# A change to a kernel

A Trainium2 kernel in Tile for eight cores. Each change is traced through the code before it is run; then its result is given, and at the end why.

## The reference

~~~python
import numpy as np
import jax
import jax.numpy as jnp
def _softmax(x, axis=-1):
    return jax.nn.softmax(x, axis=axis)
def _gelu(x):
    return jax.nn.gelu(x, approximate=True)
def _silu(x):
    return jax.nn.silu(x)
def _sigmoid(x):
    return jax.nn.sigmoid(x)
def _layernorm(x, axis=-1, eps=1e-05):
    m = jnp.mean(x, axis=axis, keepdims=True)
    v = jnp.var(x, axis=axis, keepdims=True)
    return (x - m) / jnp.sqrt(v + eps)
def _scatter_add(tgt, idx, src, axis=0):
    return tgt.at[idx].add(src)
def _segment_sum(src, seg, n):
    return jax.ops.segment_sum(src, seg, n)
kernel_name = 'mk_seq_preln_d1_jaxref_r8_f7ae14'
def setup_float32(seed: int=0):
    np.random.seed(seed)
    _w = jnp.asarray
    def _L0_attn_setup():
        import jax, jax.numpy as jnp
        import numpy as np
        DIM = 128
        HEADS = 16
        NEG = 10000000000.0
        def split_heads(v, heads):
            b, s, d = v.shape
            hd = d // heads
            v = v.reshape(b, s, hd, heads)
            return jnp.transpose(v, (0, 3, 1, 2))
        def merge_heads(v):
            b, h, s, hd = v.shape
            v = jnp.transpose(v, (0, 2, 3, 1))
            return v.reshape(b, s, h * hd)
        key = jax.random.key(0)
        kx, kq, kk, kv, ko = jax.random.split(key, 5)
        x = jax.random.normal(kx, (2, 256, DIM), dtype=jnp.float32)
        qw = 0.05 * jax.random.normal(kq, (DIM, DIM), dtype=jnp.float32)
        kw = 0.05 * jax.random.normal(kk, (DIM, DIM), dtype=jnp.float32)
        vw = 0.05 * jax.random.normal(kv, (DIM, DIM), dtype=jnp.float32)
        ow = 0.05 * jax.random.normal(ko, (DIM, DIM), dtype=jnp.float32)
        return {'x': x, 'qw': qw, 'kw': kw, 'vw': vw, 'ow': ow}
    _L0_attn_in = _L0_attn_setup()
    def _L0_ffn_setup():
        import jax, jax.numpy as jnp
        import numpy as np
        D_MODEL, D_FF, N_EXPERTS, TOP_K = (128, 512, 8, 2)
        B, S = (2, 256)
        key = jax.random.key(0)
        ks = jax.random.split(key, 7)
        scale = 0.02
        return {'x': jax.random.normal(ks[0], (B, S, D_MODEL), dtype=jnp.float32), 'W1': jax.random.normal(ks[1], (N_EXPERTS, D_MODEL, D_FF), dtype=jnp.float32) * scale, 'b1': jnp.zeros((N_EXPERTS, D_FF), dtype=jnp.float32), 'W2': jax.random.normal(ks[2], (N_EXPERTS, D_FF, D_MODEL), dtype=jnp.float32) * scale, 'b2': jnp.zeros((N_EXPERTS, D_MODEL), dtype=jnp.float32), 'Wg': jax.random.normal(ks[3], (D_MODEL, N_EXPERTS), dtype=jnp.float32) * scale, 'bg': jnp.zeros((N_EXPERTS,), dtype=jnp.float32)}
    _L0_ffn_in = _L0_ffn_setup()
    _d = {'L0_attn_x': _L0_attn_in['x'], 'L0_attn_qw': _L0_attn_in['qw'], 'L0_attn_kw': _L0_attn_in['kw'], 'L0_attn_vw': _L0_attn_in['vw'], 'L0_attn_ow': _L0_attn_in['ow'], 'L0_ffn_W1': _L0_ffn_in['W1'], 'L0_ffn_b1': _L0_ffn_in['b1'], 'L0_ffn_W2': _L0_ffn_in['W2'], 'L0_ffn_b2': _L0_ffn_in['b2'], 'L0_ffn_Wg': _L0_ffn_in['Wg'], 'L0_ffn_bg': _L0_ffn_in['bg']}
    _x0 = _d['L0_attn_x']
    _d['L0_attn_x'] = jax.random.normal(jax.random.fold_in(jax.random.key(0), 1), (4, 512, 128), dtype=_x0.dtype)
    del _x0
    return _d
def reference_float32(L0_attn_x, L0_attn_qw, L0_attn_kw, L0_attn_vw, L0_attn_ow, L0_ffn_W1, L0_ffn_b1, L0_ffn_W2, L0_ffn_b2, L0_ffn_Wg, L0_ffn_bg):
    def _L0_attn_ref(x, qw, kw, vw, ow):
        import jax, jax.numpy as jnp
        import numpy as np
        DIM = 128
        HEADS = 16
        NEG = 10000000000.0
        def split_heads(v, heads):
            b, s, d = v.shape
            hd = d // heads
            v = v.reshape(b, s, hd, heads)
            return jnp.transpose(v, (0, 3, 1, 2))
        def merge_heads(v):
            b, h, s, hd = v.shape
            v = jnp.transpose(v, (0, 2, 3, 1))
            return v.reshape(b, s, h * hd)
        b, s, d = x.shape
        Q = split_heads(x @ qw, HEADS)
        K = split_heads(x @ kw, HEADS)
        V = split_heads(x @ vw, HEADS)
        score = jnp.einsum('bhqd,bhkd->bhqk', Q, K) / jnp.sqrt(jnp.float32(d))
        causal = jnp.tril(jnp.ones((1, 1, s, s), dtype=score.dtype))
        score = score - NEG * (1.0 - causal)
        weights = jax.nn.softmax(score, axis=-1)
        attn = jnp.einsum('bhqk,bhkd->bhqd', weights, V)
        return merge_heads(attn) @ ow
    def _L0_ffn_ref(x, W1, b1, W2, b2, Wg, bg):
        import jax, jax.numpy as jnp
        import numpy as np
        D_MODEL, D_FF, N_EXPERTS, TOP_K = (128, 512, 8, 2)
        B, S = (2, 256)
        Bx, Sx, d = x.shape
        E = W1.shape[0]
        logits = jnp.einsum('bsd,de->bse', x, Wg) + bg
        topk_scores, topk_idx = jax.lax.top_k(logits, TOP_K)
        topk_scores = jax.nn.softmax(topk_scores, axis=-1)
        tokens = x.reshape(-1, d)
        idx_flat = topk_idx.reshape(-1, TOP_K)
        sc_flat = topk_scores.reshape(-1, TOP_K)
        comb = (jax.nn.one_hot(idx_flat, E, dtype=x.dtype) * sc_flat[..., None]).sum(axis=1)
        h = jnp.einsum('td,edf->etf', tokens, W1) + b1[:, None, :]
        even = (jnp.arange(E) % 2 == 0)[:, None, None]
        a = jnp.where(even, jax.nn.gelu(h, approximate=False), jax.nn.silu(h))
        y = jnp.einsum('etf,efd->etd', a, W2) + b2[:, None, :]
        out = jnp.einsum('te,etd->td', comb, y)
        return out.reshape(Bx, Sx, d)
    x = L0_attn_x
    x = x + _L0_attn_ref(_layernorm(x, axis=-1), L0_attn_qw, L0_attn_kw, L0_attn_vw, L0_attn_ow)
    x = x + _L0_ffn_ref(_layernorm(x, axis=-1), L0_ffn_W1, L0_ffn_b1, L0_ffn_W2, L0_ffn_b2, L0_ffn_Wg, L0_ffn_bg)
    return x
_drawn_inputs = setup_float32
def setup_float32(seed=0):
    import zlib
    import numpy as np
    out = dict(_drawn_inputs(seed))
    spreads = {'L0_ffn_b1': (0.0, 0.461), 'L0_ffn_b2': (0.0, 0.1), 'L0_ffn_bg': (0.0, 0.1)}
    factors = {'L0_attn_qw': 8.0, 'L0_attn_kw': 8.0}
    for name, (base, spread) in spreads.items():
        noise = np.random.default_rng([zlib.crc32(name.encode()), seed]).standard_normal(out[name].shape)
        drawn = base * np.exp(spread * noise) if base else spread * noise
        out[name] = jnp.asarray(drawn.astype(out[name].dtype))
    for name, factor in factors.items():
        out[name] = (out[name] * factor).astype(out[name].dtype)
    return out
def setup_inputs():
    return {k: jnp.asarray(v).astype(jnp.bfloat16) for k, v in setup_float32(0).items()}
def reference(**inputs):
    out = reference_float32(**{k: v.astype(jnp.float32) for k, v in inputs.items()})
    return jax.tree.map(lambda v: v.astype(jnp.bfloat16), out)
~~~

## The kernel

This version passes the check below.

~~~python
import contextlib
import numpy as np
import ml_dtypes
import concourse.bass as bass
from concourse import mybir
from concourse.libnrt import (
    PhysicalAddress,
    get_dma_mask_from_physical,
    logical_to_physical_core_id,
)
BF = mybir.dt.bfloat16
F32 = mybir.dt.float32
AF = mybir.ActivationFunctionType
OP = mybir.AluOpType
ET = mybir.EngineType
H, HD, E = 16, 8, 8
EPS = 1e-5
def bc(ap, dim, n):
    shape = list(ap.shape)
    shape[dim] = n
    return ap.broadcast_to(shape)
def input_shard_spec():
    return {"L0_attn_x": (("core_a", "core_b"), None, None)}
def _masks():
    m = np.zeros((2, 128, 64), dtype=np.float32)
    pk = np.arange(64)[:, None]
    pq = np.arange(64)[None, :]
    for own in range(2):
        for kp in range(2):
            keep = (2 * pk + kp) <= (2 * pq + own)
            m[own, kp * 64 : (kp + 1) * 64] = np.where(keep, 3.0e38, 0.0)
    return m.astype(ml_dtypes.bfloat16)
def _masks_q():
    m = np.zeros((2, 128, 2, 128), dtype=np.float32)
    pq = np.arange(128)[:, None]
    for own in range(2):
        for b in range(2):
            for kp in range(2):
                keep = 2 * (64 * b + np.arange(64)[None, :]) + kp <= 2 * pq + own
                m[own, :, b, kp * 64 : (kp + 1) * 64] = np.where(keep, 3.0e38, -3.0e38)
    return m.astype(ml_dtypes.bfloat16)
LO, HI = 1.0e-30, 1.0e30
def _head_mask():
    s = 1.0 / np.sqrt(np.float32(128.0))
    r = np.arange(128)
    m = np.zeros((128, 4), dtype=np.float32)
    m[r, (r % 32) // 8] = s
    return m
def kernel(tc, ins, outs):
    nc = tc.nc
    x = ins["L0_attn_x"]
    out = outs[0]
    mask_d = nc.inline_tensor(_masks(), name="mask_c")
    maskq_d = nc.inline_tensor(_masks_q(), name="maskq_c")
    ident_d = nc.inline_tensor(np.eye(128, dtype=np.float32).astype(ml_dtypes.bfloat16), name="ident_c")
    cst = np.zeros((128, 24), dtype=np.float32)
    cst[:, 0:8] = -np.arange(8, dtype=np.float32) * 2.0 ** -21
    cst[:, 8:16] = np.where(np.arange(8) % 2 == 0, 1.0, 0.5)
    cst[:, 16:20] = _head_mask()
    cst[0:8, 20] = np.where(np.arange(8) % 2 == 0, 1.0, 2.0)
    cst_d = nc.inline_tensor(cst, name="const_c")
    zero_d = nc.inline_tensor(np.zeros((1, 4104), dtype=ml_dtypes.bfloat16), name="zero_c")
    with contextlib.ExitStack() as es:
        sb = es.enter_context(tc.sbuf_pool(name="sb", bufs=1))
        ps = es.enter_context(tc.psum_pool(name="ps", bufs=3))
        pm = es.enter_context(tc.psum_pool(name="pm", bufs=2))
        _body(tc, nc, ins, x, out, (mask_d, maskq_d), ident_d, cst_d, zero_d, es, sb, ps, pm)
def _body(tc, nc, ins, x, out, masks_d, ident_d, cst_d, zero_d, es, sb, ps, pm):
    es.enter_context(tc.manual_schedule(engines={ET.PE, ET.Activation, ET.DVE, ET.Pool, ET.SP}))
    mask_d, maskq_d = masks_d
    V_, S_, G_, T_, Y_ = nc.vector, nc.scalar, nc.gpsimd, nc.tensor, nc.sync
    turn = [0]
    def stile(shape, dt, name):
        turn[0] += 1
        return ps.tile(shape, dt, name=name, offset=4096 * ((turn[0] - 1) % 3), bufs=1)
    x_all = [sb.tile([128, 2, 128], BF, name=f"x_all{j}") for j in range(2)]
    xv = x[0].rearrange("(j p r) d -> j p r d", j=2, p=128, r=2)
    wk = sb.tile([128, 128], BF, name="wk")
    wq = sb.tile([128, 128], BF, name="wq")
    wv = sb.tile([128, 128], BF, name="wv")
    wo = sb.tile([128, 128], BF, name="wo")
    ident = sb.tile([128, 128], BF, name="ident")
    cg = sb.tile([128, 24], F32, name="cg")
    mask = sb.tile([128, 64], BF, name="mask")
    maskq = sb.tile([128, 256], BF, name="maskq")
    x_own = sb.tile([128, 2, 128], BF, name="x_own")
    w1 = sb.tile([128, E, 512], BF, name="w1")
    w1b = sb.tile([128, E, 512], BF, name="w1b")
    wg = sb.tile([128, 8], BF, name="wg")
    wgb = sb.tile([128, 8], BF, name="wgb")
    w2 = sb.tile([128, E, 4, 128], BF, name="w2")
    b2 = sb.tile([128, E, 128], BF, name="b2")
    b2e = sb.tile([8, 128], BF, name="b2e")
    b2o = sb.tile([128, 128], BF, name="b2o")
    b2x = sb.tile([128, 4, 128], BF, name="b2x")
    w1v = ins["L0_ffn_W1"][:, :, :].rearrange("e d f -> d e f")
    hm = cg[:, 16:20]
    Y_.dma_start(out=x_all[0][:], in_=xv[0])
    S_.dma_start(out=x_all[1][:], in_=xv[1])
    G_.dma_start(out=ident[:], in_=ident_d[:])
    Y_.dma_start(out=wk[:], in_=ins["L0_attn_kw"][:, :])
    S_.dma_start(out=wq[:], in_=ins["L0_attn_qw"][:, :])
    G_.dma_start(out=cg[:], in_=cst_d[:])
    S_.preload_act_table_set("natural_log_exp_and_others")
    par64 = (T_.partition_id() % 2) * 64
    Y_.dma_start(out=wv[:], in_=ins["L0_attn_vw"][:, :])
    G_.dma_start(out=wg[1:128, :], in_=ins["L0_ffn_Wg"][1:128, :])
    G_.dma_start(out=wg[0:1, :], in_=ins["L0_ffn_bg"][:].rearrange("(o e) -> o e", o=1))
    G_.memset(wgb[0:1, :], 0.0)
    G_.dma_start(out=wgb[1:128, :], in_=bc(ins["L0_ffn_Wg"][0:1, :], 0, 127))
    par_s = Y_.partition_id() % 2
    Y_.dma_start(out=mask[:], in_=mask_d[bass.ds(par_s, 1)].rearrange("o p q -> (o p) q"))
    xo = x[0].rearrange("(j p r) d -> r p j d", j=2, p=128, r=2)
    def big(hlf):
        e4 = slice(1 - hlf, 8, 2)
        Y_.dma_start(out=w1[1:128, e4, :], in_=w1v[1:128, e4, :])
        Y_.dma_start(out=w1b[1:128, e4, :], in_=bc(w1v[0:1, e4, :], 0, 127))
    def late_loads():
        Y_.dma_start(out=b2[0:1], in_=ins["L0_ffn_b2"][:, :].rearrange("(o e) d -> o e d", o=1))
        Y_.dma_start(out=w1[0:1, :, :], in_=ins["L0_ffn_b1"][:, :].rearrange("(o e) f -> o e f", o=1))
        Y_.dma_start(out=w1b[0:1, :, :], in_=zero_d[:, 0:4096].rearrange("o (e f) -> o e f", e=8))
        big(0)
        Y_.dma_start(out=b2e[:], in_=ins["L0_ffn_b2"][:, :])
        Y_.dma_start(out=x_own[:], in_=xo[bass.ds(par_s, 1)].rearrange("o p j d -> (o p) j d"))
        Y_.dma_start(out=wo[:], in_=ins["L0_attn_ow"][:, :])
        big(1)
        Y_.dma_start(out=w2[:], in_=ins["L0_ffn_W2"][:, :, :].rearrange("e (p f) d -> p e f d", f=4))
        Y_.dma_start(out=maskq[:], in_=maskq_d[bass.ds(par_s, 1)].rearrange("o q b k -> (o q) (b k)"))
    warm = sb.tile([128, 512], BF, name="warm")
    KT = sb.tile([128, 4, 128], BF, name="KT")
    combb = sb.tile([128, 128], BF, name="combb")
    V = sb.tile([128, 4, H, 9], BF, name="V")
    P0 = [sb.tile([128, 4, 256], BF, name=f"P0_{r}") for r in range(4)]
    P1 = [sb.tile([128, 2, 512], BF, name=f"P1_{r}") for r in range(8)]
    G = sb.tile([128, 4, 2, 2, 128], BF, name="G")
    xn2 = [sb.tile([128, 128], BF, name=f"xn2_{j}") for j in range(2)]
    ones = sb.tile([128, 1], BF, name="ones")
    epsc = sb.tile([128, 1], F32, name="epsc")
    mh = sb.tile([128, 1], F32, name="mh")
    V_.memset(warm[:], 0.0)
    V_.memset(epsc[:], EPS)
    V_.memset(mh[:], -0.5)
    wps = stile([128, 2, 512], F32, "wps")
    def dummy(n, cols=512):
        for _ in range(n):
            T_.matmul(wps[:, 0, 0:cols], warm[:, 0:128], warm[:, 0:cols], start=True, stop=True)
    dummy(5)
    for t in P0 + P1:
        V_.memset(t[:, :, 0:64], 0.0)
    V_.memset(V[:, :, :, 8:9], 1.0)
    for j in range(2):
        V_.memset(xn2[j][:, 0:1], 1.0)
    V_.memset(b2[:], 0.0)
    V_.memset(ones[:], 1.0)
    late_loads()
    xT = sb.tile([128, 4, 128], BF, name="xT")
    Qx = [sb.tile([128, 4, 128], BF, name=f"Qx{j}") for j in range(2)]
    wq_p = sb.tile([128, 128], BF, name="wqp")
    wk_p = sb.tile([128, 128], BF, name="wkp")
    wv_p = wv[:].rearrange("k (d h) -> k h d", h=H)
    mv = [sb.tile([128, 2, 2], F32, name=f"mv{j}") for j in range(2)]
    rs = [sb.tile([128, 2, 1], F32, name=f"rs{j}") for j in range(2)]
    xn = [sb.tile([128, 2, 128], BF, name=f"xn{j}") for j in range(2)]
    def stats(j):
        st = sb.tile([128, 2, 6], F32, name=f"st{j}")
        for r in range(2):
            V_.bn_stats(st[:, r, :], x_all[j][:, r, :])
        for r in range(2):
            V_.bn_aggr(mv[j][:, r, :], st[:, r, :])
        for r in (slice(0, 1), slice(1, 2)) if j == 0 else (slice(0, 2),):
            S_.activation(rs[j][:, r], mv[j][:, r, 1:2], AF.Ln, bias=epsc[:], scale=1.0)
        for r in (slice(0, 1), slice(1, 2)) if j == 0 else (slice(0, 2),):
            S_.activation(rs[j][:, r], rs[j][:, r], AF.Exp, scale=-0.5)
    def norm(j, r, eng=V_):
        eng.tensor_scalar(xn[j][:, r, :], x_all[j][:, r, :], mv[j][:, r, 0:1], rs[j][:, r, :], OP.subtract, OP.mult)
    def trans(j):
        pt_ = stile([128, 2048], BF, "pt")
        pt = pt_[:, 0:256].rearrange("p (r q) -> p r q", r=2)
        for r in range(2):
            T_.transpose(pt[:, r, :], xn[j][:, r, :], ident[:])
        return pt
    def xt_evac(j, pt):
        V_.tensor_copy(
            xT[:, 2 * j : 2 * j + 2, :].rearrange("d b (r q) -> d r b q", r=2),
            pt.rearrange("d r (b q) -> d r b q", b=2),
        )
    def kq_mm(j):
        if j == 0:
            pq = pm.tile([128, 512], F32, name="pq", tag="m")[:]
            pk = pm.tile([128, 512], F32, name="pk", tag="m")[:]
        else:
            pkq = pm.tile([128, 512], F32, name="pkq", tag="m")
            pk, pq = pkq[:, 0:256], pkq[:, 256:384]
        T_.matmul(pq[:, 0:128], wq_p[:], xT[:, 2 * j : 2 * j + 2, bass.ds(par64, 64)])
        T_.matmul(pk[:, 0:256], wk_p[:], xT[:, 2 * j : 2 * j + 2, :])
        return pk, pq
    def k_evac(eng, j, pk):
        eng(KT[:, 2 * j : 2 * j + 2, :], pk[:, 0:256].rearrange("p (b k) -> p b k", b=2))
    def q_evac(j, pq, i0, n):
        V_.tensor_tensor(
            Qx[j][:, i0 : i0 + n, :],
            bc(pq[:, 0:128].unsqueeze(1), 1, n),
            bc(hm[:, i0 : i0 + n].unsqueeze(2), 2, 128),
            OP.mult,
        )
    def v_mm(j):
        pv = pm.tile([128, 2, 128], F32, name="pv", tag="m")
        for b in range(2):
            T_.matmul(pv[:, b, :], xT[:, 2 * j + b, :], wv_p)
        return pv
    def v_evac(j, pv):
        V_.tensor_copy(
            V[:, 2 * j : 2 * j + 2, :, 0:8].rearrange("k b h d -> k (b h) d"),
            pv[:].rearrange("k b (h d) -> k (b h) d", d=8),
        )
    attn = [sb.tile([128, 128], BF, name=f"attn{j}") for j in range(2)]
    rounds = [(0, gp, ip) for ip in range(2) for gp in range(2)] + [(1, gp, i) for i in range(4) for gp in range(2)]
    O = [None, None]
    m1 = mask[:].unsqueeze(1)
    def S1(dst, g, i, j, blk, q0):
        T_.matmul(
            dst,
            KT[32 * g : 32 * g + 32, blk, :],
            Qx[j][32 * g : 32 * g + 32, i, q0:128],
            start=True,
            stop=True,
            skip_group_check=True,
        )
    def S(r):
        j, _, ip = rounds[r]
        s = [stile([128, 2, 512], F32, "s") for _ in range(2)]
        if j == 0:
            for i2 in range(2):
                for blk, c0, q0, n in ((0, 64, 0, 128), (1, 0, 64, 64)):
                    for g in range(4):
                        c = 192 * i2 + c0
                        S1(s[g // 2][:, g % 2, c : c + n], g, 2 * ip + i2, 0, blk, q0)
        else:
            for blk, c0, q0, n in ((3, 0, 64, 64), (2, 64, 0, 128), (0, 192, 0, 128), (1, 320, 0, 128)):
                for g in range(4):
                    S1(s[g // 2][:, g % 2, c0 : c0 + n], g, ip, 1, blk, q0)
        return s
    def ex(r, s):
        j = rounds[r][0]
        if j == 0:
            S_.activation(
                P0[r][:].rearrange("k (g i) c -> k g i c", g=2)[:, :, :, 64:256],
                s[:, :, 0:384].rearrange("k g (i c) -> k g i c", i=2),
                AF.Exp,
            )
        else:
            S_.activation(P1[r - 4][:, :, 64:512], s[:, :, 0:448], AF.Exp)
    def mk(r):
        t, n = (P0[r], 4) if r < 4 else (P1[r - 4], 2)
        dv = t[:, :, 64:192].rearrange("k h (s q) -> k h s q", s=2)
        V_.tensor_tensor(dv, dv, bc(bc(m1.unsqueeze(1), 1, n), 2, 2), OP.min)
    def PV(r):
        j, gp, ip = rounds[r]
        if O[j] is None:
            O[j] = pm.tile([128, H, 9], F32, name="O", tag="m")
        if j == 0:
            todo = [((2 * gp + gg) * 4 + 2 * ip + i2, P0[r][:, gg * 2 + i2, :], ((0, 128), (1, 0)))
                    for gg in range(2) for i2 in range(2)]
        else:
            todo = [((2 * gp + gg) * 4 + ip, P1[r - 4][:, gg, :], ((0, 256), (1, 384), (2, 128), (3, 0)))
                    for gg in range(2)]
        for hh, p, blks in todo:
            for n, (blk, c) in enumerate(blks):
                T_.matmul(O[j][:, hh, :], p[:, c : c + 128], V[:, blk, hh, :],
                          start=(n == 0), stop=(n == len(blks) - 1))
    rc = [sb.tile([128, H, 1], F32, name=f"rc{j}") for j in range(2)]
    def fin_a(j):
        V_.reciprocal(rc[j][:], O[j][:, :, 8:9])
    def fin_b(j):
        V_.tensor_tensor(
            attn[j][:].rearrange("q (d h) -> q h d", h=H), O[j][:, :, 0:8], bc(rc[j][:], 2, 8), OP.mult
        )
    x1 = [sb.tile([128, 128], F32, name=f"x1_{j}") for j in range(2)]
    xn2T = [sb.tile([128, 128], BF, name=f"xn2T{j}") for j in range(2)]
    comb = [sb.tile([128, 8], F32, name=f"comb{j}") for j in range(2)]
    atS = [sb.tile([128, 128], BF, name=f"atS{j}") for j in range(2)]
    mv2 = [sb.tile([128, 2], F32, name=f"mv2{j}") for j in range(2)]
    rs2 = [sb.tile([128, 1], F32, name=f"rs2{j}") for j in range(2)]
    def small(j, shape, dt, name):
        return pm.tile(shape, dt, name=name, tag="m")
    def mid_t(j):
        at = small(j, [128, 128], BF, "at")
        T_.transpose(at[:], attn[j][:], ident[:])
        return lambda: V_.tensor_copy(atS[j][:], at[:])
    pos = [None, None]
    def mid_p(j):
        pos[j] = small(j, [128, 160], F32, "po")
        T_.matmul(pos[j][:, 0:128], atS[j][:], wo[:])
    def mid_o(j):
        po = pos[j][:, 0:128]
        V_.tensor_tensor(x1[j][:], po, x_own[:, j, :], OP.add)
        st = sb.tile([128, 6], F32, name=f"st2{j}")
        V_.bn_stats(st[:], x1[j][:])
        V_.bn_aggr(mv2[j][:], st[:])
        V_.tensor_scalar(rs2[j][:], mv2[j][:, 1:2], EPS, None, OP.add)
        if not j:
            mid_r(j)
    def mid_r(j):
        G_.tensor_tensor(rs2[j][:], rs2[j][:], mh[:], OP.pow)
    def mid_n(j):
        V_.tensor_scalar(xn2[j][:, 1:128], x1[j][:, 1:128], mv2[j][:, 0:1], rs2[j][:], OP.subtract, OP.mult)
    xts = [None, None]
    def mid_xt(j):
        xts[j] = small(j, [128, 128], BF, "xt")
        T_.transpose(xts[j][:], xn2[j][:], ident[:])
    def mid_xe(j):
        V_.tensor_copy(xn2T[j][:], xts[j][:])
    def mid_x(j):
        mid_xt(j)
        mid_xe(j)
    L = [sb.tile([128, 8], F32, name=f"L{j}") for j in range(2)]
    t8 = [sb.tile([128, 8], F32, name=f"t8{j}") for j in range(2)]
    gb = [sb.tile([128, 1], F32, name=f"gb{j}") for j in range(2)]
    th = [sb.tile([128, 8], F32, name=f"th{j}") for j in range(2)]
    gps = [None, None]
    def gate_mm(j):
        gps[j] = small(j, [128, 40], F32, "gp")
        T_.matmul(gps[j][:, 0:8], xn2T[j][:], wg[:])
    def gate_l(j):
        V_.tensor_tensor(L[j][:], gps[j][:, 0:8], cg[:, 0:8], OP.add)
    def gate_a(j):
        V_.max(t8[j][:], L[j][:])
        G_.tensor_scalar(gb[j][:], t8[j][:, 0:1], t8[j][:, 1:2], -0.5, OP.add, OP.mult)
    def gate_t(j):
        S_.activation(th[j][:], L[j][:], AF.Tanh, bias=gb[j][:], scale=1.0)
    cT = sb.tile([128, 128], BF, name="cT")
    cmb = [sb.tile([128, 8], F32, name=f"cm{j}") for j in range(2)]
    def gate_c(j, doubled):
        c = cmb[j]
        G_.tensor_scalar(c[:], L[j][:], t8[j][:, 1:2], 0.5, OP.is_ge, OP.mult)
        if doubled:
            G_.tensor_tensor(c[:], c[:], cg[:, 8:16], OP.mult)
    def gate_u(j):
        u = sb.tile([128, 8], F32, name=f"cu{j}")
        G_.tensor_scalar(u[:], th[j][:], 1.0, None, OP.add)
        G_.tensor_tensor(comb[j][:], u[:], cmb[j][:], OP.mult)
        if j:
            G_.tensor_tensor(combb[:, 0:8], u[:], cmb[j][:], OP.mult)
    def gate_b(j, doubled):
        gate_c(j, doubled)
        gate_u(j)
    ok = [sb.tile([128, 2, H], BF, name=f"ok{j}") for j in range(2)]
    okc = sb.tile([128, 2 * H], BF, name="okc")
    cnt = sb.tile([1, 1], mybir.dt.int32, name="cnt")
    def ok_rows(j):
        r = rc[j][:].rearrange("q h o -> q (h o)")
        G_.tensor_scalar(ok[j][:, 0], r, 1.0 / HI, None, OP.is_gt)
        G_.tensor_scalar(ok[j][:, 1], r, 1.0 / LO, None, OP.is_lt)
        G_.tensor_tensor(okc[:, j * H : (j + 1) * H], ok[j][:, 0], ok[j][:, 1], OP.mult)
    def ok_count(dst):
        T_.matmul(dst, ones[:], okc[:], start=True, stop=True, skip_group_check=True)
    def ok_sum(dst):
        with nc.allow_low_precision(reason="a count of at most 4096"):
            V_.reduce_sum(out=cnt[:], in_=dst, axis=mybir.AxisListType.X)
    def load_ok(engines):
        return nc.values_load(
            cnt[0:1, 0:1], engines=engines, skip_runtime_bounds_check_because="it is only compared, never an address"
        )
    def attn_max(j):
        O[j] = pm.tile([128, H, 9], F32, name="O", tag="m")
        nb = 2 + 2 * j
        for hh in range(H):
            g, i = hh // 4, hh % 4
            sq = stile([128, 2, 512], F32, "sq")[:, 0, 0 : nb * 128]
            T_.matmul(sq, Qx[j][32 * g : 32 * g + 32, i, :], KT[32 * g : 32 * g + 32, 0:nb, :])
            sm = sb.tile([128, 512], F32, name="sm", tag="sm", bufs=2)[:, 0 : nb * 128]
            n0 = 256 * j
            if j:
                V_.tensor_copy(sm[:, 0:n0], sq[:, 0:n0])
            V_.tensor_tensor(sm[:, n0 : n0 + 256], sq[:, n0 : n0 + 256], maskq[:], OP.min)
            mx = sb.tile([128, 1], F32, name="mx", tag="mx", bufs=2)
            V_.reduce_max(out=mx[:], in_=sm, axis=mybir.AxisListType.X)
            V_.tensor_scalar(mx[:], mx[:], -1.0, None, OP.mult)
            pr = sb.tile([128, 512], BF, name="pr", tag="pr", bufs=2)
            S_.activation(pr[:, 0 : nb * 128], sm, AF.Exp, bias=mx[:])
            pT = stile([128, 2048], BF, "pT")
            for b in range(nb):
                T_.transpose(pT[:, b * 128 : (b + 1) * 128], pr[:, b * 128 : (b + 1) * 128], ident[:])
            pS = sb.tile([128, 512], BF, name="pS", tag="pS", bufs=2)
            V_.tensor_copy(pS[:, 0 : nb * 128], pT[:, 0 : nb * 128])
            for b in range(nb):
                T_.matmul(O[j][:, hh, :], pS[:, b * 128 : (b + 1) * 128], V[:, b, hh, :],
                          start=(b == 0), stop=(b == nb - 1))
    res = [sb.tile([128, 128], BF, name=f"res{j}") for j in range(2)]
    def h_new():
        return stile([128, 2, 4, 128], F32, "h")
    def h1_mm(j, h, ei, e):
        for f in range(4):
            T_.matmul(h[:, ei, f, :], w1[:, e, f::4], xn2T[j][:])
    def h_mm(j, es_):
        h = h_new()
        for ei, e in enumerate(es_):
            h1_mm(j, h, ei, e)
        return h
    def gelu(h, k, n):
        a = sb.tile([128, n, 4, 128], BF, name="ag", tag=f"ag{n}", bufs=6)
        S_.activation(a[:], h[:, k : k + n], AF.Gelu)
        return a
    def silu_t(h):
        a = sb.tile([128, 2, 4, 128], BF, name="at", tag="at", bufs=2)
        S_.activation(a[:], h[:], AF.Silu)
        return a
    def tanh(h, k):
        t = sb.tile([128, 4, 128], BF, name="t", tag="t", bufs=4)
        S_.activation(t[:], h[:, k], AF.Tanh, scale=0.5)
        return t
    def silu(t, h, k):
        a = sb.tile([128, 4, 128], BF, name="as", tag="as", bufs=8)
        V_.scalar_tensor_tensor(a[:], t[:], 1.0, h[:, k], OP.add, OP.mult)
        return a
    def y_new(bank=None):
        if bank is None:
            return pm.tile([128, 4, 128], F32, name="y", tag="m")
        return ps.tile([128, 4, 128], F32, name="yb", offset=2048 * bank, bufs=1)
    def y_bank(j, es_, doubled=False, bank=None, bias=True):
        y = y_new(bank)
        if bias:
            y_b2(j, y, es_, 0, doubled)
        return y
    def y_b2(j, y, es_, k, doubled=False):
        n = len(es_)
        b = b2x[:, es_[0] // 2 : es_[0] // 2 + n, :] if doubled else b2[:, es_[0] : es_[-1] + 1 : 2, :]
        T_.matmul(y[:, k : k + n, :], xn2T[j][:], b, start=True, stop=False, skip_group_check=True)
    def y_mm(y, a, e, start=False):
        for f in range(4):
            T_.matmul(y, a[:, f, :], w2[:, e, f, :], start=(start and f == 0), stop=(f == 3), skip_group_check=True)
    def y_acc(j, y, k, e, src, dst):
        if src is None:
            V_.tensor_scalar(dst[:], y[:, k, :], comb[j][:, e : e + 1], None, OP.mult)
        else:
            V_.scalar_tensor_tensor(dst[:], y[:, k, :], comb[j][:, e : e + 1], src[:], OP.mult, OP.add)
    prods = []
    def y_prod(j, y, es_):
        p = sb.tile([128, 4, 128], F32, name=f"p{len(prods)}")
        st = es_[1] - es_[0]
        cm = comb[j][:, es_[0] : es_[-1] + 1 : st]
        V_.tensor_tensor(p[:], y[:], bc(cm.unsqueeze(2), 2, 128), OP.mult)
        prods.append(p)
        return p
    def y_prod_act(j, y, es_):
        p = sb.tile([128, 4, 128], F32, name=f"p{len(prods)}")
        for k, e in enumerate(es_):
            S_.activation(p[:, k], y[:, k], AF.Copy, scale=comb[j][:, e : e + 1])
        prods.append(p)
        return p
    def p0_add(a, b):
        G_.tensor_tensor(a, a, b, OP.add)
    def wsub(e, eng=G_):
        eng.tensor_tensor(w1[:, e, :], w1[:, e, :], w1b[:, e, :], OP.subtract)
    stats(0)
    G_.tensor_copy(wk_p[:].rearrange("k (h d) -> k h d", h=H), wk[:].rearrange("k (d h) -> k h d", h=H))
    G_.tensor_copy(wq_p[:].rearrange("k (h d) -> k h d", h=H), wq[:].rearrange("k (d h) -> k h d", h=H))
    G_.memset(G[:], 0.0)
    G_.memset(b2x[:], 0.0)
    G_.memset(b2o[:], 0.0)
    G_.memset(combb[:], 0.0)
    cc = es.enter_context(tc.collective(replica_groups=[list(range(8))], shared_outs=[G[:]], sems=2))
    G_.tensor_tensor(wg[:], wg[:], wgb[:], OP.subtract)
    for e in (1, 3, 5):
        wsub(e)
    stats(1)
    norm(0, 0)
    norm(0, 1)
    pt0 = [pm.tile([128, 1024], BF, name="pt0", tag="m")[:, 0:128], stile([128, 2048], BF, "pt0")[:, 0:128]]
    for r in range(2):
        T_.transpose(pt0[r], xn[0][:, r, :], ident[:])
    norm(1, 0)
    for r, copy in ((0, S_.copy), (1, V_.tensor_copy)):
        copy(xT[:, 0:2, 64 * r : 64 * r + 64], pt0[r].rearrange("d (b q) -> d b q", b=2))
    dummy(1)
    pk0, pq0 = kq_mm(0)
    norm(1, 1)
    k_evac(S_.copy, 0, pk0)
    q_evac(0, pq0, 0, 1)
    q_evac(0, pq0, 1, 1)
    pt1 = trans(1)
    s = {}
    s[0], s[1] = S(0)
    xt_evac(1, pt1)
    pv0 = v_mm(0)
    q_evac(0, pq0, 2, 2)
    ex(0, s[0])
    v_evac(0, pv0)
    pk1, pq1 = kq_mm(1)
    mk(0)
    ex(1, s[1])
    s[2], s[3] = S(2)
    PV(0)
    k_evac(V_.tensor_copy, 1, pk1)
    q_evac(1, pq1, 0, 2)
    mk(1)
    ex(2, s[2])
    ex(3, s[3])
    s[4], s[5] = S(4)
    PV(1)
    mk(2)
    PV(2)
    q_evac(1, pq1, 2, 2)
    mk(3)
    pv1 = v_mm(1)
    PV(3)
    v_evac(1, pv1)
    fin_a(0)
    fin_b(0)
    ex(4, s[4])
    mk(4)
    ex(5, s[5])
    s[6], s[7] = S(6)
    e_at = mid_t(0)
    PV(4)
    e_at()
    mk(5)
    ex(6, s[6])
    mk(6)
    mid_p(0)
    s[8], s[9] = S(8)
    PV(5)
    mid_o(0)
    wsub(7)
    wsub(0)
    wsub(2)
    ok_rows(0)
    ex(7, s[7])
    PV(6)
    mk(7)
    ex(8, s[8])
    s[10], s[11] = S(10)
    PV(7)
    mk(8)
    mid_n(0)
    ex(9, s[9])
    mid_xt(0)
    mk(9)
    V_.tensor_scalar(b2o[0:8], b2e[:], cg[0:8, 20:21], None, OP.mult)
    PV(8)
    mid_xe(0)
    gate_mm(0)
    hA = h_new()
    h1_mm(0, hA, 0, 1)
    PV(9)
    h1_mm(0, hA, 1, 3)
    ex(10, s[10])
    mk(10)
    PV(10)
    wsub(4, V_)
    ex(11, s[11])
    mk(11)
    PV(11)
    wsub(6, V_)
    hB = h_mm(0, (5, 7))
    fin_a(1)
    gate_l(0)
    fin_b(1)
    gate_a(0)
    ok_rows(1)
    a13 = silu_t(hA)
    e_at = mid_t(1)
    hC = h_new()
    h1_mm(0, hC, 0, 0)
    e_at()
    a57 = silu_t(hB)
    gate_t(0)
    gate_c(0, False)
    mid_p(1)
    h1_mm(0, hC, 1, 2)
    y0a = y_bank(0, (1, 3, 5, 7))
    y_mm(y0a[:, 0], a13[:, 0], 1)
    y_mm(y0a[:, 1], a13[:, 1], 3)
    mid_o(1)
    mid_r(1)
    gate_u(0)
    hD = h_mm(0, (4, 6))
    a0 = gelu(hC, 0, 1)
    a2 = gelu(hC, 1, 1)
    y_mm(y0a[:, 2], a57[:, 0], 5)
    y_mm(y0a[:, 3], a57[:, 1], 7)
    mid_n(1)
    a46 = gelu(hD, 0, 2)
    mid_x(1)
    p0a = y_prod(0, y0a, (1, 3, 5, 7))
    def h1(e, bank):
        h = ps.tile([128, 1, 4, 128], F32, name=f"h{e}", offset=2048 * bank, bufs=1)
        h1_mm(1, h, 0, e)
        return h
    p0b = sb.tile([128, 4, 128], F32, name="p0b")
    def prod2(y, k, e0):
        cm = comb[0][:, e0 : e0 + 3 : 2]
        V_.tensor_tensor(p0b[:, k : k + 2], y[:, k : k + 2], bc(cm.unsqueeze(2), 2, 128), OP.mult)
    def y_pair(y, e0):
        p = sb.tile([128, 2, 128], BF, name=f"pp{e0}")
        cm = comb[1][:, e0 : e0 + 3 : 2]
        V_.tensor_tensor(p[:], y[:, 0:2], bc(cm.unsqueeze(2), 2, 128), OP.mult)
        return p
    def y_one(y, e, eng):
        p = sb.tile([128, 1, 128], BF, name=f"po{e}")
        c = comb[1][:, e : e + 1]
        if eng is S_:
            S_.activation(p[:, 0], y, AF.Copy, scale=c)
        else:
            V_.tensor_scalar(p[:, 0], y, c, None, OP.mult)
        return p
    h = {}
    y0b = y_bank(0, (0, 2, 4, 6), bank=3)
    y_mm(y0b[:, 0], a0[:, 0], 0)
    h[1] = h1(1, 2)
    h[3] = h1(3, 4)
    gate_mm(1)
    ok_count(gps[1][0:1, 8:40])
    t1 = tanh(h[1], 0)
    gate_l(1)
    y_mm(y0b[:, 1], a2[:, 0], 2)
    h[5] = h1(5, 5)
    h[7] = h1(7, 0)
    p0_add(p0a[:, 0:2], p0a[:, 2:4])
    gate_a(1)
    ok_sum(gps[1][0:1, 8:40])
    prod2(y0b, 0, 0)
    gate_c(1, True)
    t3 = tanh(h[3], 0)
    gate_t(1)
    a1 = silu(t1, h[1], 0)
    t5 = tanh(h[5], 0)
    t7 = tanh(h[7], 0)
    p0_add(p0a[:, 0], x1[0][:])
    gate_u(1)
    p0_add(p0a[:, 0:2], p0b[:, 0:2])
    h[0] = h1(0, 1)
    y_mm(y0b[:, 2], a46[:, 0], 4)
    y_mm(y0b[:, 3], a46[:, 1], 6)
    a3 = silu(t3, h[3], 0)
    prod2(y0b, 2, 4)
    p0_add(p0a[:, 0:2], p0b[:, 2:4])
    G_.tensor_tensor(res[0][:], p0a[:, 0], p0a[:, 1], OP.add)
    h[2] = h1(2, 2)
    a5 = silu(t5, h[5], 0)
    g0 = gelu(h[0], 0, 1)
    y13 = y_bank(1, (1, 3), bias=False)
    y_mm(y13[:, 0], a1, 1, True)
    h[4] = h1(4, 4)
    y_mm(y13[:, 1], a3, 3, True)
    h[6] = h1(6, 3)
    R = small(1, [128, 512], F32, "R")
    def r_sum(p, first, last):
        m = p.shape[1]
        for n in range(m):
            T_.matmul(R[:, 0:128], ident[:], p[:, n], start=(first and n == 0), stop=(last and n == m - 1),
                      skip_group_check=True)
    T_.matmul(R[:, 128:256], combb[:], ident[:], start=True, stop=True, skip_group_check=True)
    a7 = silu(t7, h[7], 0)
    g2 = gelu(h[2], 0, 1)
    g4 = gelu(h[4], 0, 1)
    g6 = gelu(h[6], 0, 1)
    p13 = y_pair(y13, 1)
    V_.tensor_copy(cT[:], R[:, 128:256])
    y02 = y_bank(1, (0, 2), bank=1, bias=False)
    y5 = y_bank(1, (5,), bank=5, bias=False)
    y7 = y_bank(1, (7,), bank=0, bias=False)
    y_mm(y02[:, 0], g0[:, 0], 0, True)
    y_mm(y5[:, 0], a5, 5, True)
    y_mm(y02[:, 1], g2[:, 0], 2, True)
    y_mm(y7[:, 0], a7, 7, True)
    p02 = y_pair(y02, 0)
    p5 = y_one(y5[:, 0], 5, V_)
    p7 = y_one(y7[:, 0], 7, S_)
    y4 = y_bank(1, (4,), bank=2, bias=False)
    y_mm(y4[:, 0], g4[:, 0], 4, True)
    y6 = y_bank(1, (6,), bank=4, bias=False)
    y_mm(y6[:, 0], g6[:, 0], 6, True)
    p4 = y_one(y4[:, 0], 4, S_)
    r_sum(p13, True, False)
    T_.matmul(R[:, 0:128], cT[:], b2o[:], start=False, stop=False, skip_group_check=True)
    r_sum(p02, False, False)
    r_sum(p7, False, False)
    r_sum(p5, False, False)
    r_sum(p4, False, True)
    cA = sb.tile([128, 128], F32, name="cA")
    n_ok = load_ok([ET.PE, ET.Activation, ET.DVE, ET.Pool])
    y_acc(1, y6, 0, 6, x1[1], cA)
    V_.tensor_tensor(res[1][:], R[:, 0:128], cA[:], OP.add)
    with tc.If(n_ok < 4096, preferred_fallthrough_block=False):
        wf = small(0, [128, 512], F32, "wf")
        for _ in range(12):
            T_.matmul(wf[:], warm[:, 0:128], warm[:])
        V_.tensor_scalar(b2x[0:1], b2[0:1, 1::2, :], 2.0, None, OP.mult)
        for j in range(2):
            attn_max(j)
            fin_a(j)
            fin_b(j)
        for j in range(2):
            mid_t(j)()
            mid_p(j)
            mid_o(j)
            if j:
                mid_r(j)
            mid_n(j)
            mid_x(j)
            gate_mm(j)
            gate_l(j)
            gate_a(j)
            gate_t(j)
            gate_b(j, True)
            acc = x1[j]
            for ep in range(4):
                es_ = (ep // 2 * 4 + ep % 2, ep // 2 * 4 + ep % 2 + 2)
                h = h_mm(j, es_)
                if es_[0] % 2:
                    a = [silu(tanh(h, k), h, k)[:] for k in range(2)]
                else:
                    ag = gelu(h, 0, 2)
                    a = [ag[:, k] for k in range(2)]
                y = y_bank(j, es_, es_[0] % 2 == 1)
                for k in range(2):
                    y_mm(y[:, k], a[k], es_[k])
                for k in range(2):
                    d = sb.tile([128, 128], F32, name="fa", tag="fa", bufs=3)
                    y_acc(j, y, k, es_[k], acc, d)
                    acc = d
            G_.tensor_copy(res[j][:], acc[:])
    for arm in tc.SwitchCoreId([ET.Pool], n=512):
        rank = arm.logical % 8
        tgt = logical_to_physical_core_id(arm.logical - rank, arm.node_id_4, trn_type="TRN2")
        dmask = get_dma_mask_from_physical(arm.pa.phys, tgt)
        engs = [k for k in range(16) if dmask >> k & 1][:8]
        dmask = sum(1 << k for k in engs)
        pa = PhysicalAddress.from_phys(tgt, node_id=arm.node_id_4)
        for j in range(2):
            cc.remote_dma(
                G[:, rank // 2, j, rank % 2, :],
                res[j][:],
                remote_sem=cc.sems[j],
                pid=pa.pnc,
                routing_id=pa.rid,
                dma_engine_mask=dmask,
            )
        if rank == 0:
            for j in range(2):
                cc.wait_inc(cc.sems[j], 64, acquire=[G[:, :, j, :, :]])
    ov = out[:, :, :].rearrange("b (j p r) d -> j p b r d", j=2, p=128, r=2)
    for j in range(2):
        Y_.dma_start(out=ov[j], in_=G[:, :, j, :, :])
~~~

## The check

Each version is built for the chip and then run in the instruction-level simulator with its race detector on. The run must end, and the outputs must be finite and agree with the reference within bounds. A version can fail by a data race, a semaphore race, a deadlock, NaN or inf, wrong values, a read of memory that it has not written, or a refusal by the build. The simulator fills memory that was never written with NaN and refuses most reads of bytes that still belong to an earlier tile. Tile gives a tile its slot at its first write; tiles of one tag take their slots in the order in which the code first writes them, while other ready work may be reordered; a deadlock over slots is found when the kernel is built.

## Change 1, to the kernel above

~~~diff
--- before.py
+++ after.py
@@ -29,15 +29,27 @@
         for kp in range(2):
             keep = (2 * pk + kp) <= (2 * pq + own)
             m[own, kp * 64 : (kp + 1) * 64] = np.where(keep, 3.0e38, 0.0)
-    return m.astype(ml_dtypes.bfloat16)
+    return m
+def _masks_1():
+    m = np.zeros((2, 128, 3, 32), dtype=np.float32)
+    row = np.arange(128)[:, None]
+    pk, kp = row // 64 * 32 + row % 32, row // 32 % 2
+    pq = np.arange(32)[None, :]
+    for own in range(2):
+        up = np.where(2 * pk + kp <= 2 * (32 + pq) + own, 3.0e38, 0.0)
+        lo = np.where(2 * (row % 32) + kp <= 2 * pq + own, 3.0e38, 0.0)
+        m[own, :, 0], m[own, :, 1], m[own, :, 2] = up, up, lo
+    return np.concatenate([_masks(), m.reshape(2, 128, 96)], axis=2).astype(ml_dtypes.bfloat16)
 def _masks_q():
-    m = np.zeros((2, 128, 2, 128), dtype=np.float32)
+    m = np.zeros((2, 128, 2, 2, 128), dtype=np.float32)
     pq = np.arange(128)[:, None]
+    k = np.arange(128)[None, :]
+    order = ((k % 64, k // 64), (k // 64 * 32 + k % 32, k // 32 % 2))
     for own in range(2):
-        for b in range(2):
-            for kp in range(2):
-                keep = 2 * (64 * b + np.arange(64)[None, :]) + kp <= 2 * pq + own
-                m[own, :, b, kp * 64 : (kp + 1) * 64] = np.where(keep, 3.0e38, -3.0e38)
+        for j, (pk, kp) in enumerate(order):
+            for b in range(2):
+                keep = 2 * (64 * b + pk) + kp <= 2 * pq + own
+                m[own, :, j, b] = np.where(keep, 3.0e38, -3.0e38)
     return m.astype(ml_dtypes.bfloat16)
 LO, HI = 1.0e-30, 1.0e30
 def _head_mask():
@@ -50,7 +62,7 @@
     nc = tc.nc
     x = ins["L0_attn_x"]
     out = outs[0]
-    mask_d = nc.inline_tensor(_masks(), name="mask_c")
+    mask_d = nc.inline_tensor(_masks_1(), name="mask_c")
     maskq_d = nc.inline_tensor(_masks_q(), name="maskq_c")
     ident_d = nc.inline_tensor(np.eye(128, dtype=np.float32).astype(ml_dtypes.bfloat16), name="ident_c")
     cst = np.zeros((128, 24), dtype=np.float32)
@@ -81,8 +93,8 @@
     wo = sb.tile([128, 128], BF, name="wo")
     ident = sb.tile([128, 128], BF, name="ident")
     cg = sb.tile([128, 24], F32, name="cg")
-    mask = sb.tile([128, 64], BF, name="mask")
-    maskq = sb.tile([128, 256], BF, name="maskq")
+    mask = sb.tile([128, 160], BF, name="mask")
+    maskq = sb.tile([128, 2, 256], BF, name="maskq")
     x_own = sb.tile([128, 2, 128], BF, name="x_own")
     w1 = sb.tile([128, E, 512], BF, name="w1")
     w1b = sb.tile([128, E, 512], BF, name="w1b")
@@ -102,7 +114,7 @@
     S_.dma_start(out=wq[:], in_=ins["L0_attn_qw"][:, :])
     G_.dma_start(out=cg[:], in_=cst_d[:])
     S_.preload_act_table_set("natural_log_exp_and_others")
-    par64 = (T_.partition_id() % 2) * 64
+    par = T_.partition_id() % 2
     Y_.dma_start(out=wv[:], in_=ins["L0_attn_vw"][:, :])
     G_.dma_start(out=wg[1:128, :], in_=ins["L0_ffn_Wg"][1:128, :])
     G_.dma_start(out=wg[0:1, :], in_=ins["L0_ffn_bg"][:].rearrange("(o e) -> o e", o=1))
@@ -125,13 +137,16 @@
         Y_.dma_start(out=wo[:], in_=ins["L0_attn_ow"][:, :])
         big(1)
         Y_.dma_start(out=w2[:], in_=ins["L0_ffn_W2"][:, :, :].rearrange("e (p f) d -> p e f d", f=4))
-        Y_.dma_start(out=maskq[:], in_=maskq_d[bass.ds(par_s, 1)].rearrange("o q b k -> (o q) (b k)"))
+        Y_.dma_start(out=maskq[:], in_=maskq_d[bass.ds(par_s, 1)].rearrange("o q j b k -> (o q) j (b k)"))
     warm = sb.tile([128, 512], BF, name="warm")
     KT = sb.tile([128, 4, 128], BF, name="KT")
     combb = sb.tile([128, 128], BF, name="combb")
     V = sb.tile([128, 4, H, 9], BF, name="V")
     P0 = [sb.tile([128, 4, 256], BF, name=f"P0_{r}") for r in range(4)]
-    P1 = [sb.tile([128, 2, 512], BF, name=f"P1_{r}") for r in range(8)]
+    P1 = [sb.tile([128, 2, 448], BF, name=f"P1_{r}") for r in range(8)]
+    D1 = [sb.tile([128, 2, 320], BF, name=f"D1_{r}") for r in range(4)]
+    KX = sb.tile([128, 2, 2, 128], BF, name="KX")
+    VX = sb.tile([128, 4, 4, 18], BF, name="VX")
     G = sb.tile([128, 4, 2, 2, 128], BF, name="G")
     xn2 = [sb.tile([128, 128], BF, name=f"xn2_{j}") for j in range(2)]
     ones = sb.tile([128, 1], BF, name="ones")
@@ -145,8 +160,10 @@
         for _ in range(n):
             T_.matmul(wps[:, 0, 0:cols], warm[:, 0:128], warm[:, 0:cols], start=True, stop=True)
     dummy(5)
-    for t in P0 + P1:
+    for t in P0:
         V_.memset(t[:, :, 0:64], 0.0)
+    for t in P1:
+        V_.memset(t[:, :, 0:32], 0.0)
     V_.memset(V[:, :, :, 8:9], 1.0)
     for j in range(2):
         V_.memset(xn2[j][:, 0:1], 1.0)
@@ -179,10 +196,10 @@
         for r in range(2):
             T_.transpose(pt[:, r, :], xn[j][:, r, :], ident[:])
         return pt
-    def xt_evac(j, pt):
+    def xt_evac(pt):
         V_.tensor_copy(
-            xT[:, 2 * j : 2 * j + 2, :].rearrange("d b (r q) -> d r b q", r=2),
-            pt.rearrange("d r (b q) -> d r b q", b=2),
+            xT[:, 2:4, :].rearrange("d b (h r q) -> d r (b h) q", h=2, r=2),
+            pt.rearrange("d r (c q) -> d r c q", c=4),
         )
     def kq_mm(j):
         if j == 0:
@@ -191,7 +208,11 @@
         else:
             pkq = pm.tile([128, 512], F32, name="pkq", tag="m")
             pk, pq = pkq[:, 0:256], pkq[:, 256:384]
-        T_.matmul(pq[:, 0:128], wq_p[:], xT[:, 2 * j : 2 * j + 2, bass.ds(par64, 64)])
+        if j == 0:
+            own = xT[:, 0:2, bass.ds(par * 64, 64)]
+        else:
+            own = xT[:, 2:4, :].rearrange("d b (h w) -> d (b h) w", h=2)[:, :, bass.ds(par * 32, 32)]
+        T_.matmul(pq[:, 0:128], wq_p[:], own)
         T_.matmul(pk[:, 0:256], wk_p[:], xT[:, 2 * j : 2 * j + 2, :])
         return pk, pq
     def k_evac(eng, j, pk):
@@ -204,19 +225,35 @@
             OP.mult,
         )
     def v_mm(j):
-        pv = pm.tile([128, 2, 128], F32, name="pv", tag="m")
+        pv = pm.tile([128, 4, 128], F32, name="pv", tag="m")
         for b in range(2):
             T_.matmul(pv[:, b, :], xT[:, 2 * j + b, :], wv_p)
+        if j:
+            for b in range(2):
+                T_.matmul(pv[:, 2 + b, :], xT[:].rearrange("d b k -> d (b k)")[:, 128 * b + 192 : 128 * b + 320], wv_p)
         return pv
     def v_evac(j, pv):
         V_.tensor_copy(
             V[:, 2 * j : 2 * j + 2, :, 0:8].rearrange("k b h d -> k (b h) d"),
-            pv[:].rearrange("k b (h d) -> k (b h) d", d=8),
+            pv[:, 0:2, :].rearrange("k b (h d) -> k (b h) d", d=8),
         )
+        if j:
+            for n in range(2):
+                k = slice(64 * n, 64 * n + 64)
+                V_.tensor_copy(
+                    VX[k, :, :, 9 * n : 9 * n + 8],
+                    pv[k, 2 * n : 2 * n + 2, :].rearrange("k b (c n i d) -> k (b c) n i d", c=2, n=2, d=8)[:, :, n],
+                )
+    def kx():
+        for g in range(4):
+            k = slice(32 * g, 32 * g + 32)
+            V_.tensor_copy(KX[k, g // 2, :, 64 * (g % 2) : 64 * (g % 2) + 64], KT[k, 2:4, 0:64])
     attn = [sb.tile([128, 128], BF, name=f"attn{j}") for j in range(2)]
     rounds = [(0, gp, ip) for ip in range(2) for gp in range(2)] + [(1, gp, i) for i in range(4) for gp in range(2)]
     O = [None, None]
-    m1 = mask[:].unsqueeze(1)
+    m1 = mask[:, 0:64].unsqueeze(1)
+    mU = mask[:, 64:96].unsqueeze(1)
+    mBP = mask[:, 96:160].rearrange("k (s q) -> k s q", s=2).unsqueeze(1)
     def S1(dst, g, i, j, blk, q0):
         T_.matmul(
             dst,
@@ -236,9 +273,13 @@
                         c = 192 * i2 + c0
                         S1(s[g // 2][:, g % 2, c : c + n], g, 2 * ip + i2, 0, blk, q0)
         else:
-            for blk, c0, q0, n in ((3, 0, 64, 64), (2, 64, 0, 128), (0, 192, 0, 128), (1, 320, 0, 128)):
+            for blk, c0, q0, n in ((2, 0, 32, 96), (0, 96, 0, 128), (1, 224, 0, 128), (3, 352, 96, 32)):
                 for g in range(4):
                     S1(s[g // 2][:, g % 2, c0 : c0 + n], g, ip, 1, blk, q0)
+            for c in range(2):
+                for b in range(2):
+                    T_.matmul(s[c][:, b, 384:416], KX[:, c, b, :], Qx[1][:, ip, 64 * b : 64 * b + 32],
+                              start=True, stop=True, skip_group_check=True)
         return s
     def ex(r, s):
         j = rounds[r][0]
@@ -249,11 +290,20 @@
                 AF.Exp,
             )
         else:
-            S_.activation(P1[r - 4][:, :, 64:512], s[:, :, 0:448], AF.Exp)
+            S_.activation(P1[r - 4][:, :, 32:448], s[:, :, 0:416], AF.Exp)
     def mk(r):
-        t, n = (P0[r], 4) if r < 4 else (P1[r - 4], 2)
-        dv = t[:, :, 64:192].rearrange("k h (s q) -> k h s q", s=2)
-        V_.tensor_tensor(dv, dv, bc(bc(m1.unsqueeze(1), 1, n), 2, 2), OP.min)
+        if r < 4:
+            dv = P0[r][:, :, 64:192].rearrange("k h (s q) -> k h s q", s=2)
+            V_.tensor_tensor(dv, dv, bc(bc(m1.unsqueeze(1), 1, 4), 2, 2), OP.min)
+        else:
+            t, d = P1[r - 4], D1[r % 4]
+            V_.tensor_tensor(
+                d[:, :, 96:288].rearrange("k n (s q) -> k n s q", s=2)[:, :, :, 0:32],
+                t[:, :, 384:448].rearrange("k n (s q) -> k n s q", s=2),
+                bc(mBP, 1, 2),
+                OP.min,
+            )
+            V_.tensor_tensor(t[:, :, 32:64], t[:, :, 32:64], bc(mU, 1, 2), OP.min)
     def PV(r):
         j, gp, ip = rounds[r]
         if O[j] is None:
@@ -262,8 +312,20 @@
             todo = [((2 * gp + gg) * 4 + 2 * ip + i2, P0[r][:, gg * 2 + i2, :], ((0, 128), (1, 0)))
                     for gg in range(2) for i2 in range(2)]
         else:
-            todo = [((2 * gp + gg) * 4 + ip, P1[r - 4][:, gg, :], ((0, 256), (1, 384), (2, 128), (3, 0)))
-                    for gg in range(2)]
+            d = D1[r % 4]
+            todo = []
+            for gg in range(2):
+                t = P1[r - 4][:, gg]
+                for n, (blk, st) in enumerate(
+                    ((0, t[:, 128:256]), (1, t[:, 256:384]), (3, d[:, gg, 0:128]), (2, t[:, 0:128]))
+                ):
+                    hh = (2 * gp + gg) * 4 + ip
+                    T_.matmul(O[1][:, hh, :], st, V[:, blk, hh, :], start=(n == 0 and gg == 0), stop=False,
+                              skip_group_check=True)
+            for b in range(2):
+                hh = 8 * gp + ip
+                T_.matmul(O[1][:, hh : hh + 5 : 4, :], d[:, b, 192 - 64 * b : 320 - 64 * b], VX[:, 2 * b + gp, ip, :],
+                          start=False, stop=(b == 1), skip_group_check=True)
         for hh, p, blks in todo:
             for n, (blk, c) in enumerate(blks):
                 T_.matmul(O[j][:, hh, :], p[:, c : c + 128], V[:, blk, hh, :],
@@ -372,7 +434,7 @@
             n0 = 256 * j
             if j:
                 V_.tensor_copy(sm[:, 0:n0], sq[:, 0:n0])
-            V_.tensor_tensor(sm[:, n0 : n0 + 256], sq[:, n0 : n0 + 256], maskq[:], OP.min)
+            V_.tensor_tensor(sm[:, n0 : n0 + 256], sq[:, n0 : n0 + 256], maskq[:, j], OP.min)
             mx = sb.tile([128, 1], F32, name="mx", tag="mx", bufs=2)
             V_.reduce_max(out=mx[:], in_=sm, axis=mybir.AxisListType.X)
             V_.tensor_scalar(mx[:], mx[:], -1.0, None, OP.mult)
@@ -455,7 +517,13 @@
     stats(0)
     G_.tensor_copy(wk_p[:].rearrange("k (h d) -> k h d", h=H), wk[:].rearrange("k (d h) -> k h d", h=H))
     G_.tensor_copy(wq_p[:].rearrange("k (h d) -> k h d", h=H), wq[:].rearrange("k (d h) -> k h d", h=H))
+    G_.memset(KX[:], 0.0)
     G_.memset(G[:], 0.0)
+    G_.memset(VX[:], 0.0)
+    G_.memset(VX[0:64, :, :, 8:9], 1.0)
+    G_.memset(VX[64:128, :, :, 17:18], 1.0)
+    for t in D1:
+        G_.memset(t[:], 0.0)
     G_.memset(b2x[:], 0.0)
     G_.memset(b2o[:], 0.0)
     G_.memset(combb[:], 0.0)
@@ -481,7 +549,7 @@
     pt1 = trans(1)
     s = {}
     s[0], s[1] = S(0)
-    xt_evac(1, pt1)
+    xt_evac(pt1)
     pv0 = v_mm(0)
     q_evac(0, pq0, 2, 2)
     ex(0, s[0])
@@ -493,6 +561,7 @@
     PV(0)
     k_evac(V_.tensor_copy, 1, pk1)
     q_evac(1, pq1, 0, 2)
+    kx()
     mk(1)
     ex(2, s[2])
     ex(3, s[3])
~~~

### Trace

1. The diff, in order.
 - `_masks` returns float32. New `_masks_1` appends 96 columns (`up`, `up`, `lo`). `_masks_q` gains a j axis.
 - `mask` becomes [128,160] and `maskq` [128,2,256], with their DMAs.
 - `par64` becomes `par`, scaled where used.
 - `P1` narrows to 448 columns. `D1` (4 tiles), `KX` and `VX` are new.
 - `xt_evac` and the j=1 query operand take a 32-pair interleave.
 - `v_mm` gives `pv` four slices; `v_evac(1)` also fills `VX`; `kx()` fills `KX`.
 - S, ex, mk and PV of j=1 use new columns. `attn_max` picks `maskq[:, j]`.
 - Pool memsets are added, and `kx()` is called before `mk(1)`.

2. Key order. `xt_evac` writes xT[:, 2:4] as `(h r q)` with h=2, r=2, q=32, from `pt` with c=4 and c=(b h). Token pair p=32c+q. Within a block, column k holds pair k//64*32+k%32 and parity k//32%2. That is `pk, kp` in `_masks_1` and `order[1]` in `_masks_q`. The (b h) merge is legal, since b steps 128 = 2·64. The j=1 query operand is `[:, :, bass.ds(par * 32, 32)]`, 4×32 columns in order p, the order of `x_own`. For par 0 or 1 it ends at 32 or 64, inside w=64. j=0 keeps `par * 64`.

3. Score columns, round 4. S1 writes block 2 to 0:96 (queries 32..127), block 0 to 96:224, block 1 to 224:352, block 3 to 352:384 (queries 96..127). `q0:128` gives 96, 128, 128 and 32 columns, equal to each n. The extras fill 384:416 of both halves b of both tiles c. `ex` reads 0:416, so every column it reads is written. 416·4 = 1664 bytes fits a 2 KiB bank.

4. Are the extras the right products? `KX[k, g//2, :, 64*(g%2) : ...]` takes KT[k, 2:4, 0:64] for k = 32g..32g+31; the rest is zero from Pool. For c=0, columns 0:64 contract only g=0 rows and 64:128 only g=1. Qx[1][:, ip] is already masked to rows of head index ip. So rows 0:64 are head 8c+ip and rows 64:128 head 8c+4+ip, on the first 64 keys of block 2+b, queries 64b..64b+31. All causal pairs are covered: queries 0..31 use block 2's first half; 32..63 block 2; 64..95 block 2 and block 3's first half; 96..127 both blocks.

5. Masks. After `ex`, P1 columns 32:64 are block 2 for queries 32..63, masked by `mU` (64:96, `up`). Queries from 64 on see all of block 2, whose largest key position is 127. Columns 384:416 are block 3 for queries 96..127, masked by `mBP[0]`, again `up`. Columns 416:448 take `lo`, with `row % 32` and `row // 32 % 2`, right for both stacked heads. Destinations are D1 96:128 and 192:224. Shapes are [128,2,2,32] on all three operands, all in SBUF starting at partition 0.

6. PV stationaries. Block 2 is t[0:128] with 0:32 zeroed by `V_.memset(t[:, :, 0:32], 0.0)`. Blocks 0 and 1 are 128:256 and 256:384. Block 3 is d[0:128], zero but for 96:128. For b=0, d[192:320] puts the extras at queries 0..31; for b=1, d[128:256] puts them at 64..95. D1's other columns stay zero from `G_.memset(t[:], 0.0)`. Does reuse spoil D1? mk(8) writes D1[0] after PV(4) read it, in code order, and Tile orders the WAR; mk(9..11) follow PV(5..7) likewise.

7. VX. Xt flat 192:320 is the second half of block 1, then the first 64 keys of block 2; 320:448 is the second half of block 2, then block 3's first 64. Thus pv[64:128, 2:4] holds the keys that KX stacks at rows 64:128, and pv[0:64, 0:2] those at 0:64. `(c n i d)` splits heads as 8c+4n+i; index (b c) is 2b+gp. Ones sit at 8 for rows 0:64 and at 17 for rows 64:128, cross terms are zero. The output `hh : hh + 5 : 4` is two heads × 9 = 18 columns; hh=11 gives 11 and 15, within 16. PSUM and SBUF operands both start at partition 64. `pv` fills exactly one bank, and its four matmuls are complete singles.

8. Does `start=(n == 0 and gg == 0)` lose or keep stale sums? The Trainium skill's PSUM page says `first_mm` clears written-bits over the whole bank in the quadrants written. M=128 covers all four quadrants, so gg=1's first matmul finds clear bits and overwrites. The extras then add onto the two heads of this same round. The next round's start clears bits, not data, and earlier heads receive nothing more. Round 4's start also clears bits left by earlier tiles in that slot. Matmuls run in program order.

9. Row tiles in one bank: S1 with g=0 (rows 0..31) and the full-K extra both write s[0][:, 0]. The PSUM page warns of two different row tiles writing one bank at once. Could they overlap? The extra occupies all four row groups, including the group the S1 used, so it is not a disjoint tile running beside it; the skill's collision measurement concerns different row tiles of one tiling mode. Columns are disjoint, so neither overwrites the other's scores. This is the least certain point, but nothing printed makes it a conflict.

10. First reads. KX, VX and D1 memsets on Pool precede, in code, the DVE writes and PE reads; Tile carries these dependencies. kx() follows `k_evac(…, 1, pk1)` and precedes S(4). v_evac(1) precedes PV(4). Q index 1 is ready by `q_evac(1, pq1, 0, 2)` for S(6), and 2..3 by the later call, ahead of S(8).

11. Slots and space. The `stile` calls and tag "m" allocations keep their count and sequence, so slots rotate as before. kx() waits on nothing that follows it on DVE or PE. SBUF grows 5120+1024+576+192+512−2048 = 5376 bytes per partition; the large tiles (w1, w1b, w2 at 8 KiB each, P0 8 KiB, P1 14 KiB, work tags of some tens of KiB) leave the usable 208 KiB far off.

12. Fallback branch. attn_max(1) uses KT, V and `maskq[:, 1]`, all in the new key order; attn_max(0) uses the old order. The `ok` test still reads the reciprocals of O. Masked infinities become 0 through `min`, as required before PV.

13. Weighing. Layouts, masks, zero regions and shapes agree by count. The riskiest new access is gg=1's accumulation without a start in O[1]; the whole-bank clear by `start=(n == 0 and gg == 0)` closes it. The full-K write into row-tiled banks leaves a small doubt. The version should pass.

Verdict before the run: it passes the check (chance of passing: 84 in 100).

### Result

The version passed the check.

## Why change 1 passed

A near version gave wrong values:

~~~text
AssertionError: relative error 3.630733e-02 > 2e-2
assert 0.036307328201833876 < 0.02
~~~

From that version to this one:

~~~diff
--- before.py
+++ after.py
@@ -321,6 +321,7 @@
                 ):
                     hh = (2 * gp + gg) * 4 + ip
-                    T_.matmul(O[1][:, hh, :], st, V[:, blk, hh, :], start=(n == 0), stop=(n == 3), skip_group_check=True)
-            for b in range(0):
+                    T_.matmul(O[1][:, hh, :], st, V[:, blk, hh, :], start=(n == 0 and gg == 0), stop=False,
+                              skip_group_check=True)
+            for b in range(2):
                 hh = 8 * gp + ip
                 T_.matmul(O[1][:, hh : hh + 5 : 4, :], d[:, b, 192 - 64 * b : 320 - 64 * b], VX[:, 2 * b + gp, ip, :],
~~~

Queries 0..31 of the second half get their keys in the first 64 columns of block 2 from the extras alone, and queries 64..95 theirs in the first 64 columns of block 3. P1's block 2 columns 0:32 are zeroed by `V_.memset(t[:, :, 0:32], 0.0)`, and the block 3 stationary `d[:, gg, 0:128]` holds scores only in 96:128. `for b in range(2):` brings those keys in through `d[:, b, 192 - 64 * b : 320 - 64 * b]` and `VX`, values and ones columns together.

The near version has `range(0)` there. Those keys then drop out of both numerator and denominator for half of the second half's queries. What remains is finite, hence 3.630733e-02 against 2e-2. Its `start=(n == 0)` for each gg was harmless without extras, since the first head receives no later matmul.

With extras, no matmul of a round after its first may carry a start. The Trainium skill's PSUM page states that a matmul with `first_mm` clears written-bits over the bank in the quadrants it writes. A second start at gg=1 would clear the first head's bits, so the extra would overwrite its sum. `start=(n == 0 and gg == 0)` avoids that; extras together with a per-head start were not run.

The trace in hindsight. The forecast was right. Steps 4, 7 and 8 decided it: the extras cover the missing query and key pairs, VX pairs the right keys with the right heads, and one start per round keeps the first head's partial sum. One clause of step 12 is too wide: in `attn_max(1)` blocks 0 and 1 of KT and V keep the old key order, and only blocks 2 and 3 have the new one. Those two blocks are copied unmasked there and KT and V agree on their order, so the step's conclusion stands. Step 9 rested on an inference that a full-K matmul cannot run beside a 32-row one writing the same bank. The pass shows that the simulator raises nothing there and settles nothing about the chip. No printed run shows whether the fallback branch of step 12 was taken.

To carry over. When part of an attention product moves to extra matmuls that add to several heads in one PSUM bank, check that every allowed query and key pair is still summed once, and that no later start in that bank clears the written-bits of a head still to be added to.
